# A change to a kernel

A Trainium2 kernel in Tile for eight cores. Each change is traced through the code before it is run; then its result is given, and at the end why.

## The inputs

From the reference program:

~~~python
kernel_name = 'mk_vit_tower_d1_tok_img1024_r4_c116bf'
~~~

The reference program's inputs, by name, type and shape, before any split over the cores:

~~~text
x: bfloat16 [64, 3, 64, 64]
L0_tok_W: bfloat16 [256, 768]
L0_tok_b: bfloat16 [256]
L0_tok_pos_emb: bfloat16 [16, 256]
L0_attn_W_q: bfloat16 [256, 256]
L0_attn_W_dkv: bfloat16 [256, 64]
L0_attn_W_uk: bfloat16 [64, 256]
L0_attn_W_uv: bfloat16 [64, 256]
L0_attn_W_o: bfloat16 [256, 256]
L0_attn_ln_gamma: bfloat16 [64]
L0_attn_ln_beta: bfloat16 [64]
L0_ffn_gate_w: bfloat16 [8, 256]
L0_ffn_gate_bias: bfloat16 [8]
L0_ffn_w1: bfloat16 [8, 256, 256]
L0_ffn_w3: bfloat16 [8, 256, 256]
L0_ffn_w2: bfloat16 [8, 256, 256]
L0_ffn_sw1: bfloat16 [512, 256]
L0_ffn_sw3: bfloat16 [512, 256]
L0_ffn_sw2: bfloat16 [256, 512]
~~~

## The kernel

This version passes the check below.

~~~python
from contextlib import ExitStack
import numpy as np
import ml_dtypes
import concourse.tile as tile
from concourse import mybir
from concourse.replica_groups import PhysicalAddress, get_dma_mask_from_physical, logical_to_physical_core_id
BF = mybir.dt.bfloat16
F32 = mybir.dt.float32
AF = mybir.ActivationFunctionType
ALU = mybir.AluOpType
AX = mybir.AxisListType
ALL = ("core_a", "core_b", "hbm")
GROUP = [list(range(8))]
def input_shard_spec():
    return {
        "x": (ALL, None, None, None),
        "L0_ffn_w1": (ALL, None, None),
        "L0_ffn_w3": (ALL, None, None),
        "L0_ffn_w2": (ALL, None, None),
        "L0_ffn_sw1": (ALL, None),
        "L0_ffn_sw3": (ALL, None),
        "L0_ffn_sw2": (ALL, None),
    }
def host_constants():
    p = np.arange(128)
    posel = np.zeros((32, 128))
    posel[:16] = np.arange(16)[:, None] == p[None, :] % 16
    posel[16] = 1.0
    causal = np.zeros((32, 64))
    kk = np.arange(64) % 16
    causal[:16] = np.where(kk[None, :] <= np.arange(16)[:, None], 0.0, -1e30)
    cb = np.concatenate([posel, causal], axis=1).astype(ml_dtypes.bfloat16)
    half = 8
    inv = 1.0 / 10000.0 ** (np.arange(half) / half)
    d = p % 16
    ang = np.arange(16)[None, :] * inv[d % half][:, None]
    cos = np.cos(ang)
    sin = np.sin(ang) * np.where(d < half, -1.0, 1.0)[:, None]
    parity = ((p[:, None] // 16) % 2) == np.arange(2)[None, :]
    cf = np.concatenate([cos, sin, parity], axis=1).astype(np.float32)
    return cb, cf
def kernel(tc: tile.TileContext, ins: dict, outs: list) -> None:
    nc = tc.nc
    out = outs[0]
    cb_h, cf_h = host_constants()
    cb_d = nc.inline_tensor(cb_h, name="const_bf")
    cf_d = nc.inline_tensor(cf_h, name="const_f32")
    V, A, P, mm = nc.vector, nc.scalar, nc.gpsimd, nc.tensor.matmul
    ENG = mybir.EngineType
    with (
        tc.sbuf_pool(name="sb", bufs=1) as sb,
        tc.sbuf_pool(name="wk", bufs=2) as wk,
        tc.psum_pool(name="ph", bufs=1) as ph,
        tc.manual_schedule(engines={ENG.PE, ENG.DVE, ENG.Activation, ENG.Pool}),
    ):
        def T(shape, name, dt=BF):
            return sb.tile(shape, dt, name=name)
        def ps_t(shape):
            return pm.tile(shape, BF, name="tp", tag="mm")
        def ps_m(shape=(128, 512)):
            return pm.tile(list(shape), F32, name="mm", tag="mm")
        stage = ExitStack()
        late = tc.psum_pool(name="pm1", bufs=3)
        pm1 = late.__enter__()
        pm = pm0 = stage.enter_context(tc.psum_pool(name="pm0", bufs=4))
        cb = T([32, 192], "cb")
        ident_t = T([128, 128], "ident")
        identf = T([128, 128], "identf", F32)
        cf = T([128, 34], "cf", F32)
        eps = T([128, 1], "eps", F32)
        wz = T([128, 512], "wz")
        xs = T([96, 16, 4, 16], "xs")
        pb = T([17, 256], "pb")
        wq = T([128, 2, 256], "wq")
        wd = T([128, 2, 64], "wd")
        wukv = T([64, 2, 256], "wukv")
        wo = T([128, 2, 256], "wo")
        gb = T([64, 2], "gb")
        gw = T([8, 256], "gw")
        gbias = T([128, 8], "gbias")
        s13 = T([128, 256], "s13")
        s2 = T([32, 512], "s2")
        dma, dmc = nc.sync.dma_start, nc.gpsimd.dma_start
        V.memset(wz[:], 0.0)
        V.memset(eps[:], 1e-5)
        avg = T([128, 128], "avg")
        V.memset(avg[:], 1.0 / 256)
        VE = T([128, 8, 2, 2, 16], "VE")
        E = T([128, 2, 288], "E")
        V.memset(VE[:], 0.0)
        V.memset(E[:], 0.0)
        ya = T([128, 7, 256], "ya")
        V.memset(ya[:], 0.0)
        OE = T([128, 2, 32], "OE")
        V.memset(OE[:], 0.0)
        for i in range(2):
            V.memset(OE[:, i, i * 16:(i + 1) * 16], 1.0)
        wT = T([128, 6, 256], "wT")
        mine = [T([128, 512], "mine%d" % i) for i in range(3)] + [T([128, 128], "mine3")]
        A.preload_act_table_set("natural_log_exp_and_others")
        dmc(out=cb[:], in_=cb_d[:, :])
        P.memset(ident_t[:], 1.0)
        P.affine_select(out=ident_t[:], in_=ident_t[:], pattern=[[-1, 128]], compare_op=ALU.is_equal, fill=0.0, base=0, channel_multiplier=1)
        dmc(out=pb[0:16, :], in_=ins["L0_tok_pos_emb"][:, :])
        dmc(out=pb[16:17, :], in_=ins["L0_tok_b"][:].unsqueeze(0))
        dmc(out=wd[:], in_=ins["L0_attn_W_dkv"].rearrange("(a p) f -> p a f", p=128))
        dma(out=xs[:], in_=ins["x"].rearrange("b c (ph i) (pw j) -> (b c ph) i pw j", i=16, j=16))
        nc.sync.dma_start_transpose(out=wT[:], in_=ins["L0_tok_W"][:, :])
        dma(out=wq[:], in_=ins["L0_attn_W_q"].rearrange("(a p) f -> p a f", p=128))
        wtr = lambda m, n: nc.sync.dma_start_transpose(out=m[:].rearrange("p (k o) -> p k o", k=2), in_=ins["L0_ffn_" + n].rearrange("e o i -> (e o) i"))
        wtr(mine[0], "w1")
        dma(out=s13[0:64, :], in_=ins["L0_ffn_sw1"][:, :])
        dma(out=s13[64:128, :], in_=ins["L0_ffn_sw3"][:, :])
        wtr(mine[1], "w3")
        dma(out=s2[:], in_=ins["L0_ffn_sw2"][:, :])
        wtr(mine[2], "w2")
        dma(out=wo[:], in_=ins["L0_attn_W_o"].rearrange("(a p) f -> p a f", p=128))
        dma(out=gbias[:], in_=ins["L0_ffn_gate_bias"][:].unsqueeze(0).to_broadcast([128, 8]))
        dmc(out=wukv[:, 0, :], in_=ins["L0_attn_W_uk"][:, :])
        wqr = T([128, 2, 256], "wqr")
        wukr = T([64, 256], "wukr")
        q4 = lambda t: t.rearrange("p (h s d) -> p h s d", s=2, d=8)
        dmc(out=gb[:, 0:1], in_=ins["L0_attn_ln_gamma"][:].unsqueeze(1))
        dmc(out=gb[:, 1:2], in_=ins["L0_attn_ln_beta"][:].unsqueeze(1))
        dmc(out=cf[:], in_=cf_d[:, :])
        for s in range(2):
            P.tensor_copy(q4(wukr[:])[:, :, s, :], q4(wukv[:, 0, :])[:, :, 1 - s, :])
        dmc(out=wukv[:, 1, :], in_=ins["L0_attn_W_uv"][:, :])
        dmc(out=gw[:], in_=ins["L0_ffn_gate_w"][:, :])
        gbf = T([64, 2], "gbf", F32)
        P.tensor_copy(gbf[:], gb[:])
        P.tensor_copy(identf[:], ident_t[:])
        ident = ident_t[:]
        posel = cb[0:17, 0:128]
        selq = cb[0:16, 0:128]
        causal = cb[0:16, 128:192]
        cs = cf[:, 0:32].rearrange("p (r t) -> p r t", r=2)
        par = cf[:, 32:34]
        def warm(n, cols=128):
            w = pm1.tile([128, 512], F32, name="mm", tag="mm")
            for _ in range(n):
                mm(w[:, 0:cols], lhsT=wz[:, 0:128], rhs=wz[:, 0:cols], start=True, stop=True)
        warm(22)
        xq = T([96, 4, 16, 16], "xq")
        xT_p = [ps_t([128, 3, 4, 8, 4]) for _ in range(2)]
        for ih in range(2):
            V.tensor_copy(xq[:].rearrange("p w i j -> p i w j")[:, ih * 8:ih * 8 + 8], xs[:, ih * 8:ih * 8 + 8])
            for pw in range(4):
                nc.tensor.transpose(xT_p[ih][:, :, pw].rearrange("p c b h -> p b c h"),
                                    xq[:, pw, ih * 8:(ih + 1) * 8, :].rearrange("p i j -> p (i j)"), ident[0:96, 0:96])
        xT = [T([128, 3, 32, 4], "xT%d" % i) for i in range(2)]
        for e, i in ((V.tensor_copy, 0), (A.copy, 1)):
            e(xT[i][:], xT_p[i][:].rearrange("p c w b h -> p c (b h) w"))
        h = ph.tile([128, 256], F32, name="h")
        def hmm(kt):
            mm(h[:], lhsT=xT[kt % 2][:, kt // 2].rearrange("p a b -> p (a b)"), rhs=wT[:, kt], start=kt == 0, stop=kt == 5, skip_group_check=True)
        f2 = lambda t: t.rearrange("p a b -> p (a b)")
        warm(5)
        for kt in (0, 2, 4):
            hmm(kt)
        mm(h[:], lhsT=posel, rhs=pb[:], start=False, stop=False, skip_group_check=True)
        for kt in (1, 3, 5):
            hmm(kt)
        ad_p = ps_m()
        for k in range(2):
            mm(ad_p[:, 0:64], lhsT=avg[:], rhs=wd[:, k], start=k == 0, stop=k == 1)
        wdc = T([128, 2, 64], "wdc")
        V.tensor_tensor(out=wdc[:], in0=wd[:], in1=ad_p[:, 0:64].unsqueeze(1).to_broadcast([128, 2, 64]), op=ALU.subtract)
        av_p = ps_m()
        for k in range(2):
            mm(av_p[:, 0:256], lhsT=avg[:], rhs=wq[:, k], start=k == 0, stop=k == 1, skip_group_check=True)
        def stats(src):
            st = wk.tile([128, 6], F32, name="st", tag="st")
            mv = wk.tile([128, 2], F32, name="mv", tag="mv")
            V.bn_stats(out=st[:], in_=src)
            V.bn_aggr(out=mv[:], in_=st[:])
            return mv
        def rstd(mv, e=eps):
            ls = wk.tile([128, 1], F32, name="ls", tag="ls")
            rs = wk.tile([128, 1], F32, name="rs", tag="rs")
            A.activation(out=ls[:], in_=mv[:, 1:2], func=AF.Ln, bias=e[:])
            A.activation(out=rs[:], in_=ls[:], func=AF.Exp, scale=-0.5)
            return rs
        def norm(out, src, mv, rs):
            V.tensor_scalar(out=out, in0=src, scalar1=mv[:, 0:1], scalar2=rs[:], op0=ALU.subtract, op1=ALU.mult)
        mine_s = T([128, 4, 64], "mine_s")
        gwT = T([128, 2, 8], "gwT")
        ngs = T([128, 8], "ngs", F32)
        hb = T([128, 256], "hb")
        A.copy(hb[:], h[:])
        av = T([128, 256], "av", F32)
        A.copy(av[:], av_p[:, 0:256])
        wqc = T([128, 2, 256], "wqc")
        for k in range(2):
            P.tensor_tensor(out=wqc[:, k], in0=wq[:, k], in1=av[:], op=ALU.subtract)
        for k in range(2):
            for sw in range(2):
                P.tensor_copy(q4(wqr[:, k, :])[:, :, sw, :], q4(wqc[:, k, :])[:, :, 1 - sw, :])
        s_p = ps_t([128, 2, 128])
        for k in range(2):
            nc.tensor.transpose(s_p[:, k], s13[:, k * 128:(k + 1) * 128], ident)
        hb_p = ps_t([128, 2, 128])
        for k in range(2):
            nc.tensor.transpose(hb_p[:, k], hb[:, k * 128:(k + 1) * 128], ident)
        hbT = T([128, 2, 128], "hbT")
        V.tensor_copy(hbT[:], hb_p[:])
        lat = ps_m()
        for k in range(2):
            mm(lat[:, 0:64], lhsT=hbT[:, k], rhs=wdc[:, k, :], start=k == 0, stop=k == 1)
        st1, stl, mv1, mvl = T([128, 6], "st1", F32), T([128, 6], "stl", F32), T([128, 2], "mv1", F32), T([128, 2], "mvl", F32)
        V.bn_stats(out=st1[:], in_=hb[:])
        V.bn_stats(out=stl[:], in_=lat[:, 0:64])
        V.bn_aggr(out=mv1[:], in_=st1[:])
        V.bn_aggr(out=mvl[:], in_=stl[:])
        eps2, ls1, lsl, rs1, rsl = [T([128, 1], n, F32) for n in ("eps2", "ls1", "lsl", "rs1", "rsl")]
        V.tensor_scalar(out=eps2[:], in0=mv1[:, 1:2], scalar1=1e-5, scalar2=1e-10, op0=ALU.mult, op1=ALU.add)
        A.activation(out=ls1[:], in_=mv1[:, 1:2], func=AF.Ln, bias=eps[:])
        A.activation(out=lsl[:], in_=mvl[:, 1:2], func=AF.Ln, bias=eps2[:])
        A.activation(out=rs1[:], in_=ls1[:], func=AF.Exp, scale=-0.5)
        A.activation(out=rsl[:], in_=lsl[:], func=AF.Exp, scale=-0.5)
        A.copy(f2(mine_s[:]), f2(s_p[:]))
        rs_p = ps_m()
        mm(rs_p[:, 0:128], lhsT=rs1[:].to_broadcast([128, 128]), rhs=identf[:], start=True, stop=True)
        csq = T([128, 2, 8, 16], "csq", F32)
        V.tensor_tensor(out=csq[:], in0=rs_p[:, 0:128].rearrange("p (b t) -> p b t", t=16).unsqueeze(1).to_broadcast([128, 2, 8, 16]),
                        in1=cs.unsqueeze(2).to_broadcast([128, 2, 8, 16]), op=ALU.mult)
        q_p = ps_m()
        for hg in range(2):
            for r, w in enumerate((wqc, wqr)):
                o = (r * 2 + hg) * 128
                for k in range(2):
                    mm(q_p[:, o:o + 128], lhsT=w[:, k, hg * 128:(hg + 1) * 128], rhs=hbT[:, k], start=k == 0, stop=k == 1)
        ev1, ev3, ev2 = [T([128, 8, 512], "ev%d" % i) for i in range(3)]
        evs2 = T([128, 8, 128], "evs2")
        every_s = T([128, 4, 8, 64], "every_s")
        parts = [(e[:], m[:], "R p f -> S p R f") for e, m in zip((ev1, ev3, ev2, evs2), mine)]
        parts.insert(2, (every_s[:], mine_s[:], "R p k i -> S p k R i"))
        tq = T([128, 2, 2, 128], "tq")
        v3 = lambda t: t.rearrange("p (a t) -> p a t", t=16)
        v4 = lambda t: t.rearrange("p (r a t) -> p r a t", r=2, t=16)
        bcs = lambda n: cs.unsqueeze(2).to_broadcast([128, 2, n, 16])
        qv = q_p[:].rearrange("p (r g t) -> p r g t", r=2, g=2)
        bc1 = lambda r: csq[:, r].rearrange("p b t -> p (b t)").unsqueeze(1).to_broadcast([128, 2, 128])
        latn = T([128, 64], "latn")
        norm(latn[:], lat[:, 0:64], mvl, rsl)
        V.tensor_tensor(out=tq[:, 0], in0=qv[:, 0], in1=bc1(0), op=ALU.mult)
        pm = pm1
        l_p = ps_t([64, 128])
        nc.tensor.transpose(l_p[:], latn[:], ident)
        latT = T([64, 128], "latT")
        qT = T([128, 256], "qT")
        V.tensor_scalar(out=latT[:], in0=l_p[:], scalar1=gbf[:, 0:1], scalar2=gbf[:, 1:2], op0=ALU.mult, op1=ALU.add)
        V.tensor_tensor(out=tq[:, 1], in0=qv[:, 1], in1=bc1(1), op=ALU.mult)
        V.tensor_tensor(out=qT[:], in0=tq[:, 0].rearrange("p g t -> p (g t)"), in1=tq[:, 1].rearrange("p g t -> p (g t)"), op=ALU.add)
        k_p = [ps_m(), ps_m()]
        for hg in range(2):
            for r, w in enumerate((wukv[:, 0, :], wukr[:])):
                mm(k_p[hg][:, r * 128:r * 128 + 128], lhsT=w[:, hg * 128:(hg + 1) * 128], rhs=latT[:], start=True, stop=True)
        v_p = ps_m()
        mm(v_p[:, 0:256], lhsT=latT[:], rhs=wukv[:, 1, :], start=True, stop=True)
        warm(4)
        QE = T([128, 16, 2, 16], "QE")
        for i in range(2):
            A.activation(out=QE[:, :, i, :], in_=v3(qT[:]), func=AF.Copy, scale=par[:, i:i + 1])
        for i in range(2):
            A.copy(VE[:, :, i, i, :], v_p[:, 0:256].rearrange("p (g i t) -> p g i t", i=2, t=16)[:, :, i, :])
        tk = T([128, 2, 2, 128], "tk")
        kT = T([128, 2, 8, 16], "kT")
        kv = [t[:, 0:256].rearrange("p (r a t) -> p r a t", r=2, t=16) for t in k_p]
        for hg in range(2):
            V.tensor_tensor(out=tk[:, :, hg].rearrange("p r (a t) -> p r a t", t=16), in0=kv[hg], in1=bcs(8), op=ALU.mult)
        for hg in range(2):
            V.tensor_tensor(out=kT[:, hg].rearrange("p b t -> p (b t)"), in0=tk[:, 0, hg], in1=tk[:, 1, hg], op=ALU.add)
        stage.close()
        pq = stage.enter_context(tc.psum_pool(name="pq1", bufs=1))
        S = pq.tile([128, 4, 512], F32, name="S", tag="quad")
        for hp in range(4):
            mm(S[:, hp, 0:64], lhsT=selq, rhs=causal, start=True, stop=False, skip_group_check=True)
        mx = T([128, 2, 4, 2], "mx", F32)
        sm = T([128, 2, 4, 2, 16], "sm", F32)
        PX = T([128, 2, 2, 4, 32], "PX")
        bk = lambda t: t.unsqueeze(3).to_broadcast([128, 4, 2, 16])
        Sv = [S[:, :, hg * 32:hg * 32 + 32].rearrange("p c (g k) -> p c g k", k=16) for hg in range(2)]
        HG = range(2)
        for hg in HG:
            for b in range(8):
                for hp in range(4):
                    r, c, o = 32 * hp, 32 * (b // 2), hg * 32 + (b % 2) * 16
                    mm(S[c:c + 32, hp, o:o + 16], lhsT=QE[r:r + 32, hg * 8 + b].rearrange("p i t -> p (i t)"), rhs=kT[r:r + 32, hg, b, :],
                       start=False, stop=True, tile_position=(r, c), skip_group_check=True)
        m_p = ps_t([128, 512])
        for k in range(4):
            nc.tensor.transpose(m_p[:, k * 32:(k + 1) * 32], s2[:, k * 128:(k + 1) * 128], ident[0:32, 0:32])
        for hg in HG:
            V.tensor_reduce(out=mx[:, hg], in_=Sv[hg], axis=AX.X, op=ALU.max)
        for hg in HG:
            V.tensor_tensor(out=sm[:, hg], in0=Sv[hg], in1=bk(mx[:, hg]), op=ALU.subtract)
            dst = E[:, hg].rearrange("p (i s) -> p i s", i=2)[:, :, 0:128].rearrange("p i (c z k) -> p c i z k", z=2, k=16)[:, :, :, 0]
            A.activation(out=dst, in_=sm[:, hg], func=AF.Exp, scale=0.25)
        A.copy(mine[3][:], m_p[:, 0:128])
        with tc.collective(replica_groups=GROUP, shared_outs=[p[0] for p in parts], sems=5) as cc:
            incs = [cc.remote_dma_broadcast_einops(o, m, remote_sem=r, repeat=pat) for (o, m, pat), r in zip(parts, cc.sems)]
            for (o, m, pat), r, n in zip(parts, cc.sems, incs):
                cc.wait_inc(r, n, acquire=[o])
        warm(12)
        for hg in HG:
            V.transpose(out=PX[:, hg].rearrange("p i c t -> p (i c t)"), in_=E[:, hg, 0:256])
        gw_p = ps_t([128, 2, 8])
        for k in range(2):
            nc.tensor.transpose(gw_p[:, k], gw[:, k * 128:(k + 1) * 128], ident[0:8, 0:8])
        A.copy(gwT[:], gw_p[:])
        gs_p = ps_m()
        for k in range(2):
            mm(gs_p[:, 0:8], lhsT=avg[:], rhs=gwT[:, k], start=k == 0, stop=k == 1)
        A.activation(out=ngs[:], in_=gs_p[:, 0:8], func=AF.Copy, scale=-256.0)
        o_p = pq.tile([128, 4, 512], F32, name="o_p", tag="quad")
        oT = [T([128, 4, 32], "oT%d" % i) for i in range(2)]
        oS = [T([128, 4, 32], "oS%d" % i, F32) for i in range(2)]
        def av(hg):
            for i in range(2):
                for hp in range(4):
                    for j in range(4):
                        r, c, o = 32 * j, 32 * hp, hg * 32
                        mm(o_p[c:c + 32, j, o:o + 32], lhsT=VE[r:r + 32, hg * 4 + hp, i].rearrange("p i t -> p (i t)"),
                           rhs=PX[r:r + 32, hg, :, hp, i * 16:(i + 1) * 16], start=i == 0, stop=i == 1, tile_position=(r, c), skip_group_check=True)
        av(0)
        for i in range(2):
            for hp in range(4):
                for j in range(4):
                    r, c = 32 * j, 32 * hp
                    mm(o_p[c:c + 32, j, 64:128], lhsT=OE[r:r + 32, i], rhs=PX[r:r + 32, :, :, hp, i * 16:(i + 1) * 16],
                       start=i == 0, stop=i == 1, tile_position=(r, c), skip_group_check=True)
        av(1)
        for hg in HG:
            A.activation(out=oS[hg][:], in_=o_p[:, :, 64 + hg * 32:96 + hg * 32], func=AF.Ln)
        for hg in HG:
            A.activation(out=oS[hg][:], in_=oS[hg][:], func=AF.Exp, scale=-1.0)
        for hg in HG:
            V.tensor_tensor(out=oT[hg][:], in0=o_p[:, :, hg * 32:hg * 32 + 32], in1=oS[hg][:], op=ALU.mult)
        for hg in HG:
            mm(h[:], lhsT=oT[hg][:].rearrange("p j t -> p (j t)"), rhs=wo[:, hg, :], start=False, stop=hg == 1, skip_group_check=True)
        stage.close()
        pf = stage.enter_context(tc.psum_pool(name="pf", bufs=1))
        mv2 = stats(h[:])
        warm(12)
        hf = T([128, 2, 128], "hf", F32)
        A.copy(hf[:].rearrange("p a b -> p (a b)"), h[:])
        hT_p = pm.tile([128, 2, 128], F32, name="mm", tag="mm")
        for k in range(2):
            nc.tensor.transpose(hT_p[:, k], hf[:, k], identf[:])
        rs2 = rstd(mv2)
        A.preload_act_table_set("silu_and_others")
        x2 = T([128, 256], "x2")
        x2T = T([128, 2, 128], "x2T")
        norm(x2[:], h[:], mv2, rs2)
        warm(5)
        x2_p = ps_t([128, 2, 128])
        for k in range(2):
            nc.tensor.transpose(x2_p[:, k], x2[:, k * 128:(k + 1) * 128], ident)
        hi = T([128, 2, 128], "hi")
        lo = T([128, 2, 128], "lo")
        V.tensor_copy(hi[:], hT_p[:])
        V.tensor_copy(x2T[:], x2_p[:])
        V.tensor_tensor(out=lo[:], in0=hT_p[:], in1=hi[:], op=ALU.subtract)
        rsh = T([128, 1], "rsh", F32)
        V.tensor_scalar(out=rsh[:], in0=rs2[:], scalar1=0.5, scalar2=None, op0=ALU.mult)
        fa = [[pf.tile([128, 512], F32, name="f%d%d" % (i, j)) for j in range(2)] for i in range(2)]
        hu = [T([128, 512], "hu%d" % c) for c in range(5)]
        hg_ = [T([128, 512], "hg%d" % c) for c in range(4)] + [hu[4]]
        us = [T([128, 512], "us%d" % c) for c in range(5)]
        GB = [T([128, 512], "GB%d" % i) for i in range(2)]
        slot = {0: 0, 1: 1, 2: 0, 3: 1, 4: 0}
        def ab(c, parts=(0, 1)):
            for which in parts:
                for blk in range(4):
                    for k in range(2):
                        if c == 4:
                            lw = every_s[:, k * 2 + which, 2 * blk:2 * blk + 2, :].rearrange("p r i -> p (r i)")
                        else:
                            o = k * 256 + (blk % 2) * 128
                            lw = (ev1, ev3)[which][:, 2 * c + blk // 2, o:o + 128]
                        mm(fa[slot[c]][which][:, blk * 128:(blk + 1) * 128], lhsT=lw, rhs=x2T[:, k, :], start=k == 0, stop=k == 1)
        def silu(c):
            A.activation(out=us[c][:], in_=fa[slot[c]][0][:], func=AF.Silu)
        def prod(c):
            V.tensor_tensor(out=hu[c][:], in0=us[c][:], in1=fa[slot[c]][1][:], op=ALU.mult)
        def gate(c, eng):
            e4 = lambda t: t.rearrange("p (e i t) -> p e i t", e=2, i=2)
            eng.tensor_tensor(out=e4(hg_[c][:]), in0=e4(hu[c][:]), in1=GB[c // 2][:, (c % 2) * 256:(c % 2) * 256 + 256].rearrange("p (e t) -> p e t", e=2).unsqueeze(2).to_broadcast([128, 2, 2, 128]), op=ALU.mult)
        def w2(c):
            for blk in range(4):
                if c == 4:
                    rw, o = evs2[:, :, blk * 32:(blk + 1) * 32], h[:].rearrange("p (r d) -> p r d", r=8)
                else:
                    k = (blk % 2) * 256
                    rw, o = ev2[:, 2 * c + blk // 2, k:k + 256], h[:]
                mm(o, lhsT=hg_[c][:, blk * 128:(blk + 1) * 128], rhs=rw, start=False, stop=blk == 3, skip_group_check=True)
        ab(0, (0,))
        silu(0)
        lg = ps_m()
        for n, t in enumerate((hi, lo)):
            for k in range(2):
                mm(lg[:, 0:8], lhsT=t[:, k, :], rhs=gwT[:, k, :], start=n + k == 0, stop=n + k == 2)
        ab(0, (1,))
        R = lambda n, w=8: T([128, w], n, F32)
        lc, lm, ls, th, de, ex, sg, sbi, top, G = R("lc"), R("lm", 1), R("ls"), R("th"), R("de"), R("ex"), R("sg"), R("sbi"), R("top"), T([128, 8], "G")
        se, re = R("se", 1), R("re", 1)
        V.scalar_tensor_tensor(out=lc[:], in0=ngs[:], scalar=mv2[:, 0:1], in1=lg[:, 0:8], op0=ALU.mult, op1=ALU.add)
        V.tensor_reduce(out=lm[:], in_=lc[:], axis=AX.X, op=ALU.max)
        V.tensor_scalar(out=ls[:], in0=lc[:], scalar1=lm[:], scalar2=None, op0=ALU.subtract)
        A.activation(out=th[:], in_=ls[:], func=AF.Tanh, scale=rsh[:])
        prod(0)
        ab(1)
        silu(1)
        V.tensor_scalar(out=de[:], in0=th[:], scalar1=-1.0, scalar2=1.0, op0=ALU.mult, op1=ALU.add)
        V.reciprocal(de[:], de[:])
        V.scalar_tensor_tensor(out=ex[:], in0=th[:], scalar=1.0, in1=de[:], op0=ALU.add, op1=ALU.mult)
        V.tensor_reduce(out=se[:], in_=ex[:], axis=AX.X, op=ALU.add)
        ab(2)
        prod(1)
        silu(2)
        V.scalar_tensor_tensor(out=sbi[:], in0=gbias[:], scalar=se[:], in1=ex[:], op0=ALU.mult, op1=ALU.add)
        V.reciprocal(re[:], se[:])
        V.max(out=top[:], in_=sbi[:])
        V.tensor_scalar(out=sg[:], in0=ex[:], scalar1=re[:], scalar2=None, op0=ALU.mult)
        V.scalar_tensor_tensor(out=G[:], in0=sbi[:], scalar=top[:, 1:2], in1=sg[:], op0=ALU.is_ge, op1=ALU.mult)
        ab(3)
        prod(2)
        silu(3)
        for j in range(2):
            g4 = ps_m()
            for e in range(4):
                mm(g4[:, e * 128:(e + 1) * 128], lhsT=G[:, j * 4 + e:j * 4 + e + 1].to_broadcast([128, 128]), rhs=ident, start=True, stop=True)
            A.copy(GB[j][:], g4[:])
        ab(4)
        silu(4)
        prod(3)
        gate(0, V)
        w2(0)
        gate(1, V)
        w2(1)
        gate(2, V)
        w2(2)
        gate(3, V)
        w2(3)
        prod(4)
        w2(4)
        y = T([128, 256], "y")
        A.copy(y[:], h[:])
        rows = out.rearrange("b t d -> (b t) d").rearrange("(r p) d -> p r d", p=128)
        nc.sync.dma_start(out=rows[:, 0], in_=y[:])
        with tc.collective(replica_groups=GROUP, shared_outs=[ya[:]], sems=1) as cc:
            for arm in tc.SwitchCoreId([ENG.Pool], n=128):
                rank = arm.logical % 8
                chip = [logical_to_physical_core_id(arm.logical - rank + r, arm.node_id_4, trn_type="TRN2") for r in range(8)]
                masks = [get_dma_mask_from_physical(src, chip[0]) for src in chip]
                if rank == 0:
                    cc.wait_entry_barrier(synchronizes=[ya[:]])
                    cc.wait_inc(cc.sems[0], sum(m.bit_count() for m in masks[1:]), acquire=[ya[:]])
                else:
                    pa = PhysicalAddress.from_phys(chip[0])
                    cc.remote_dma(ya[:, rank - 1], y[:], remote_sem=cc.sems[0], pid=pa.pnc, routing_id=pa.rid,
                                  dma_engine_mask=masks[rank])
        nc.sync.dma_start(out=rows[:, 1:8], in_=ya[:])
        stage.close()
        late.__exit__(None, None, None)
~~~

## The check

Each version is built for the chip and then run in the instruction-level simulator with its race detector on. The run must end, and the outputs must be finite and agree with the reference within bounds. A version can fail by a data race, a semaphore race, a deadlock, NaN or inf, wrong values, a read of memory that it has not written, or a refusal by the build. The simulator fills memory that was never written with NaN and refuses most reads of bytes that still belong to an earlier tile. Tile gives a tile its slot at its first write; tiles of one tag take their slots in the order in which the code first writes them, while other ready work may be reordered; a deadlock over slots is found when the kernel is built.

## Change 1, to the kernel above

~~~diff
--- before.py
+++ after.py
@@ -89,12 +89,15 @@
         E = T([128, 2, 288], "E")
         V.memset(VE[:], 0.0)
         V.memset(E[:], 0.0)
-        ya = T([128, 7, 256], "ya")
-        V.memset(ya[:], 0.0)
         OE = T([128, 2, 32], "OE")
         V.memset(OE[:], 0.0)
         for i in range(2):
             V.memset(OE[:, i, i * 16:(i + 1) * 16], 1.0)
+        navg = T([128, 128], "navg")
+        V.memset(navg[:], -1.0 / 256)
+        ya = T([128, 7, 256], "ya")
+        V.memset(ya[:], 0.0)
+        cen = T([128, 128], "cen")
         wT = T([128, 6, 256], "wT")
         mine = [T([128, 512], "mine%d" % i) for i in range(3)] + [T([128, 128], "mine3")]
         A.preload_act_table_set("natural_log_exp_and_others")
@@ -108,11 +111,12 @@
         nc.sync.dma_start_transpose(out=wT[:], in_=ins["L0_tok_W"][:, :])
         dma(out=wq[:], in_=ins["L0_attn_W_q"].rearrange("(a p) f -> p a f", p=128))
         wtr = lambda m, n: nc.sync.dma_start_transpose(out=m[:].rearrange("p (k o) -> p k o", k=2), in_=ins["L0_ffn_" + n].rearrange("e o i -> (e o) i"))
+        dma(out=gw[:], in_=ins["L0_ffn_gate_w"][:, :])
         wtr(mine[0], "w1")
         dma(out=s13[0:64, :], in_=ins["L0_ffn_sw1"][:, :])
         dma(out=s13[64:128, :], in_=ins["L0_ffn_sw3"][:, :])
+        dma(out=s2[:], in_=ins["L0_ffn_sw2"][:, :])
         wtr(mine[1], "w3")
-        dma(out=s2[:], in_=ins["L0_ffn_sw2"][:, :])
         wtr(mine[2], "w2")
         dma(out=wo[:], in_=ins["L0_attn_W_o"].rearrange("(a p) f -> p a f", p=128))
         dma(out=gbias[:], in_=ins["L0_ffn_gate_bias"][:].unsqueeze(0).to_broadcast([128, 8]))
@@ -123,24 +127,27 @@
         dmc(out=gb[:, 0:1], in_=ins["L0_attn_ln_gamma"][:].unsqueeze(1))
         dmc(out=gb[:, 1:2], in_=ins["L0_attn_ln_beta"][:].unsqueeze(1))
         dmc(out=cf[:], in_=cf_d[:, :])
+        dmc(out=wukv[:, 1, :], in_=ins["L0_attn_W_uv"][:, :])
         for s in range(2):
             P.tensor_copy(q4(wukr[:])[:, :, s, :], q4(wukv[:, 0, :])[:, :, 1 - s, :])
-        dmc(out=wukv[:, 1, :], in_=ins["L0_attn_W_uv"][:, :])
-        dmc(out=gw[:], in_=ins["L0_ffn_gate_w"][:, :])
+        for k in range(2):
+            for s in range(2):
+                P.tensor_copy(q4(wqr[:, k, :])[:, :, s, :], q4(wq[:, k, :])[:, :, 1 - s, :])
         gbf = T([64, 2], "gbf", F32)
-        P.tensor_copy(gbf[:], gb[:])
-        P.tensor_copy(identf[:], ident_t[:])
         ident = ident_t[:]
         posel = cb[0:17, 0:128]
         selq = cb[0:16, 0:128]
         causal = cb[0:16, 128:192]
         cs = cf[:, 0:32].rearrange("p (r t) -> p r t", r=2)
         par = cf[:, 32:34]
-        def warm(n, cols=128):
-            w = pm1.tile([128, 512], F32, name="mm", tag="mm")
+        def bank():
+            return pm1.tile([128, 512], F32, name="mm", tag="mm")
+        def warm(n, w=None, cols=128):
+            w = bank() if w is None else w
             for _ in range(n):
                 mm(w[:, 0:cols], lhsT=wz[:, 0:128], rhs=wz[:, 0:cols], start=True, stop=True)
-        warm(22)
+        w0 = bank()
+        warm(20, w0)
         xq = T([96, 4, 16, 16], "xq")
         xT_p = [ps_t([128, 3, 4, 8, 4]) for _ in range(2)]
         for ih in range(2):
@@ -155,7 +162,9 @@
         def hmm(kt):
             mm(h[:], lhsT=xT[kt % 2][:, kt // 2].rearrange("p a b -> p (a b)"), rhs=wT[:, kt], start=kt == 0, stop=kt == 5, skip_group_check=True)
         f2 = lambda t: t.rearrange("p a b -> p (a b)")
-        warm(5)
+        warm(3, w0)
+        V.tensor_tensor(out=cen[:], in0=ident, in1=navg[:], op=ALU.add)
+        V.tensor_copy(identf[:], ident)
         for kt in (0, 2, 4):
             hmm(kt)
         mm(h[:], lhsT=posel, rhs=pb[:], start=False, stop=False, skip_group_check=True)
@@ -163,12 +172,9 @@
             hmm(kt)
         ad_p = ps_m()
         for k in range(2):
-            mm(ad_p[:, 0:64], lhsT=avg[:], rhs=wd[:, k], start=k == 0, stop=k == 1)
-        wdc = T([128, 2, 64], "wdc")
-        V.tensor_tensor(out=wdc[:], in0=wd[:], in1=ad_p[:, 0:64].unsqueeze(1).to_broadcast([128, 2, 64]), op=ALU.subtract)
-        av_p = ps_m()
-        for k in range(2):
-            mm(av_p[:, 0:256], lhsT=avg[:], rhs=wq[:, k], start=k == 0, stop=k == 1, skip_group_check=True)
+            mm(ad_p[:, 0:64], lhsT=navg[:], rhs=wd[:, k], start=k == 0, stop=k == 1)
+        nad = T([128, 64], "nad")
+        V.tensor_copy(nad[:], ad_p[:, 0:64])
         def stats(src):
             st = wk.tile([128, 6], F32, name="st", tag="st")
             mv = wk.tile([128, 2], F32, name="mv", tag="mv")
@@ -188,53 +194,53 @@
         ngs = T([128, 8], "ngs", F32)
         hb = T([128, 256], "hb")
         A.copy(hb[:], h[:])
-        av = T([128, 256], "av", F32)
-        A.copy(av[:], av_p[:, 0:256])
-        wqc = T([128, 2, 256], "wqc")
-        for k in range(2):
-            P.tensor_tensor(out=wqc[:, k], in0=wq[:, k], in1=av[:], op=ALU.subtract)
-        for k in range(2):
-            for sw in range(2):
-                P.tensor_copy(q4(wqr[:, k, :])[:, :, sw, :], q4(wqc[:, k, :])[:, :, 1 - sw, :])
-        s_p = ps_t([128, 2, 128])
-        for k in range(2):
-            nc.tensor.transpose(s_p[:, k], s13[:, k * 128:(k + 1) * 128], ident)
+        warm(6, w0)
         hb_p = ps_t([128, 2, 128])
         for k in range(2):
             nc.tensor.transpose(hb_p[:, k], hb[:, k * 128:(k + 1) * 128], ident)
         hbT = T([128, 2, 128], "hbT")
         V.tensor_copy(hbT[:], hb_p[:])
+        warm(4, w0)
         lat = ps_m()
         for k in range(2):
-            mm(lat[:, 0:64], lhsT=hbT[:, k], rhs=wdc[:, k, :], start=k == 0, stop=k == 1)
+            for j, w in enumerate((wd[:, k, :], nad[:])):
+                mm(lat[:, 0:64], lhsT=hbT[:, k], rhs=w, start=k + j == 0, stop=k + j == 2)
+        hc_p = ps_m()
+        for k in range(2):
+            for j in range(2):
+                mm(hc_p[:, k * 128:(k + 1) * 128], lhsT=(cen if j == k else navg)[:], rhs=hbT[:, j], start=j == 0, stop=j == 1)
+        hcT = T([128, 2, 128], "hcT")
+        A.copy(f2(hcT[:]), hc_p[:, 0:256])
+        t_p = pm1.tile([128, 512], BF, name="tp", tag="mm")
+        for k in range(2):
+            nc.tensor.transpose(t_p[:, k * 128:(k + 1) * 128], s13[:, k * 128:(k + 1) * 128], ident)
+        for k in range(2):
+            nc.tensor.transpose(t_p[:, 256 + k * 8:264 + k * 8], gw[:, k * 128:(k + 1) * 128], ident[0:8, 0:8])
+        A.copy(f2(mine_s[:]), t_p[:, 0:256])
+        A.copy(f2(gwT[:]), t_p[:, 256:272])
         st1, stl, mv1, mvl = T([128, 6], "st1", F32), T([128, 6], "stl", F32), T([128, 2], "mv1", F32), T([128, 2], "mvl", F32)
         V.bn_stats(out=st1[:], in_=hb[:])
         V.bn_stats(out=stl[:], in_=lat[:, 0:64])
         V.bn_aggr(out=mv1[:], in_=st1[:])
         V.bn_aggr(out=mvl[:], in_=stl[:])
-        eps2, ls1, lsl, rs1, rsl = [T([128, 1], n, F32) for n in ("eps2", "ls1", "lsl", "rs1", "rsl")]
+        eps2, rs1, rsl = [T([128, 1], n, F32) for n in ("eps2", "rs1", "rsl")]
         V.tensor_scalar(out=eps2[:], in0=mv1[:, 1:2], scalar1=1e-5, scalar2=1e-10, op0=ALU.mult, op1=ALU.add)
-        A.activation(out=ls1[:], in_=mv1[:, 1:2], func=AF.Ln, bias=eps[:])
-        A.activation(out=lsl[:], in_=mvl[:, 1:2], func=AF.Ln, bias=eps2[:])
-        A.activation(out=rs1[:], in_=ls1[:], func=AF.Exp, scale=-0.5)
-        A.activation(out=rsl[:], in_=lsl[:], func=AF.Exp, scale=-0.5)
-        A.copy(f2(mine_s[:]), f2(s_p[:]))
+        P.tensor_scalar(out=rs1[:], in0=mv1[:, 1:2], scalar1=1e-5, scalar2=-0.5, op0=ALU.add, op1=ALU.pow)
+        P.tensor_scalar(out=rsl[:], in0=mvl[:, 1:2], scalar1=eps2[:], scalar2=-0.5, op0=ALU.add, op1=ALU.pow)
+        P.tensor_copy(gbf[:], gb[:])
         rs_p = ps_m()
         mm(rs_p[:, 0:128], lhsT=rs1[:].to_broadcast([128, 128]), rhs=identf[:], start=True, stop=True)
-        csq = T([128, 2, 8, 16], "csq", F32)
-        V.tensor_tensor(out=csq[:], in0=rs_p[:, 0:128].rearrange("p (b t) -> p b t", t=16).unsqueeze(1).to_broadcast([128, 2, 8, 16]),
-                        in1=cs.unsqueeze(2).to_broadcast([128, 2, 8, 16]), op=ALU.mult)
         q_p = ps_m()
         for hg in range(2):
-            for r, w in enumerate((wqc, wqr)):
+            for r, w in enumerate((wq, wqr)):
                 o = (r * 2 + hg) * 128
                 for k in range(2):
-                    mm(q_p[:, o:o + 128], lhsT=w[:, k, hg * 128:(hg + 1) * 128], rhs=hbT[:, k], start=k == 0, stop=k == 1)
+                    mm(q_p[:, o:o + 128], lhsT=w[:, k, hg * 128:(hg + 1) * 128], rhs=hcT[:, k], start=k == 0, stop=k == 1)
         ev1, ev3, ev2 = [T([128, 8, 512], "ev%d" % i) for i in range(3)]
         evs2 = T([128, 8, 128], "evs2")
         every_s = T([128, 4, 8, 64], "every_s")
-        parts = [(e[:], m[:], "R p f -> S p R f") for e, m in zip((ev1, ev3, ev2, evs2), mine)]
-        parts.insert(2, (every_s[:], mine_s[:], "R p k i -> S p k R i"))
+        parts = [(e[:], m[:], "R p f -> S p R f") for e, m in zip((ev1, ev3, evs2, ev2), (mine[0], mine[1], mine[3], mine[2]))]
+        parts.insert(0, (every_s[:], mine_s[:], "R p k i -> S p k R i"))
         tq = T([128, 2, 2, 128], "tq")
         v3 = lambda t: t.rearrange("p (a t) -> p a t", t=16)
         v4 = lambda t: t.rearrange("p (r a t) -> p r a t", r=2, t=16)
@@ -243,14 +249,23 @@
         bc1 = lambda r: csq[:, r].rearrange("p b t -> p (b t)").unsqueeze(1).to_broadcast([128, 2, 128])
         latn = T([128, 64], "latn")
         norm(latn[:], lat[:, 0:64], mvl, rsl)
-        V.tensor_tensor(out=tq[:, 0], in0=qv[:, 0], in1=bc1(0), op=ALU.mult)
+        csq = T([128, 2, 8, 16], "csq", F32)
+        V.tensor_tensor(out=csq[:], in0=rs_p[:, 0:128].rearrange("p (b t) -> p b t", t=16).unsqueeze(1).to_broadcast([128, 2, 8, 16]),
+                        in1=cs.unsqueeze(2).to_broadcast([128, 2, 8, 16]), op=ALU.mult)
         pm = pm1
         l_p = ps_t([64, 128])
         nc.tensor.transpose(l_p[:], latn[:], ident)
+        for k in range(4):
+            nc.tensor.transpose(t_p[:, 272 + k * 32:304 + k * 32], s2[:, k * 128:(k + 1) * 128], ident[0:32, 0:32])
+        for k in range(2):
+            mm(rs_p[:, 128:136], lhsT=avg[:], rhs=gwT[:, k], start=k == 0, stop=k == 1)
         latT = T([64, 128], "latT")
         qT = T([128, 256], "qT")
-        V.tensor_scalar(out=latT[:], in0=l_p[:], scalar1=gbf[:, 0:1], scalar2=gbf[:, 1:2], op0=ALU.mult, op1=ALU.add)
-        V.tensor_tensor(out=tq[:, 1], in0=qv[:, 1], in1=bc1(1), op=ALU.mult)
+        A.activation(out=latT[:], in_=l_p[:], func=AF.Identity, scale=gbf[:, 0:1], bias=gbf[:, 1:2])
+        A.copy(mine[3][:], t_p[:, 272:400])
+        A.activation(out=ngs[:], in_=rs_p[:, 128:136], func=AF.Copy, scale=-256.0)
+        for r in range(2):
+            V.tensor_tensor(out=tq[:, r], in0=qv[:, r], in1=bc1(r), op=ALU.mult)
         V.tensor_tensor(out=qT[:], in0=tq[:, 0].rearrange("p g t -> p (g t)"), in1=tq[:, 1].rearrange("p g t -> p (g t)"), op=ALU.add)
         k_p = [ps_m(), ps_m()]
         for hg in range(2):
@@ -288,16 +303,12 @@
                     r, c, o = 32 * hp, 32 * (b // 2), hg * 32 + (b % 2) * 16
                     mm(S[c:c + 32, hp, o:o + 16], lhsT=QE[r:r + 32, hg * 8 + b].rearrange("p i t -> p (i t)"), rhs=kT[r:r + 32, hg, b, :],
                        start=False, stop=True, tile_position=(r, c), skip_group_check=True)
-        m_p = ps_t([128, 512])
-        for k in range(4):
-            nc.tensor.transpose(m_p[:, k * 32:(k + 1) * 32], s2[:, k * 128:(k + 1) * 128], ident[0:32, 0:32])
         for hg in HG:
             V.tensor_reduce(out=mx[:, hg], in_=Sv[hg], axis=AX.X, op=ALU.max)
         for hg in HG:
             V.tensor_tensor(out=sm[:, hg], in0=Sv[hg], in1=bk(mx[:, hg]), op=ALU.subtract)
             dst = E[:, hg].rearrange("p (i s) -> p i s", i=2)[:, :, 0:128].rearrange("p i (c z k) -> p c i z k", z=2, k=16)[:, :, :, 0]
             A.activation(out=dst, in_=sm[:, hg], func=AF.Exp, scale=0.25)
-        A.copy(mine[3][:], m_p[:, 0:128])
         with tc.collective(replica_groups=GROUP, shared_outs=[p[0] for p in parts], sems=5) as cc:
             incs = [cc.remote_dma_broadcast_einops(o, m, remote_sem=r, repeat=pat) for (o, m, pat), r in zip(parts, cc.sems)]
             for (o, m, pat), r, n in zip(parts, cc.sems, incs):
@@ -305,14 +316,6 @@
         warm(12)
         for hg in HG:
             V.transpose(out=PX[:, hg].rearrange("p i c t -> p (i c t)"), in_=E[:, hg, 0:256])
-        gw_p = ps_t([128, 2, 8])
-        for k in range(2):
-            nc.tensor.transpose(gw_p[:, k], gw[:, k * 128:(k + 1) * 128], ident[0:8, 0:8])
-        A.copy(gwT[:], gw_p[:])
-        gs_p = ps_m()
-        for k in range(2):
-            mm(gs_p[:, 0:8], lhsT=avg[:], rhs=gwT[:, k], start=k == 0, stop=k == 1)
-        A.activation(out=ngs[:], in_=gs_p[:, 0:8], func=AF.Copy, scale=-256.0)
         o_p = pq.tile([128, 4, 512], F32, name="o_p", tag="quad")
         oT = [T([128, 4, 32], "oT%d" % i) for i in range(2)]
         oS = [T([128, 4, 32], "oS%d" % i, F32) for i in range(2)]
@@ -352,8 +355,8 @@
         A.preload_act_table_set("silu_and_others")
         x2 = T([128, 256], "x2")
         x2T = T([128, 2, 128], "x2T")
-        norm(x2[:], h[:], mv2, rs2)
-        warm(5)
+        norm(x2[:], hf[:].rearrange("p a b -> p (a b)"), mv2, rs2)
+        warm(3)
         x2_p = ps_t([128, 2, 128])
         for k in range(2):
             nc.tensor.transpose(x2_p[:, k], x2[:, k * 128:(k + 1) * 128], ident)
@@ -367,9 +370,10 @@
         fa = [[pf.tile([128, 512], F32, name="f%d%d" % (i, j)) for j in range(2)] for i in range(2)]
         hu = [T([128, 512], "hu%d" % c) for c in range(5)]
         hg_ = [T([128, 512], "hg%d" % c) for c in range(4)] + [hu[4]]
+        ORDER = (4, 0, 1, 2, 3)
         us = [T([128, 512], "us%d" % c) for c in range(5)]
         GB = [T([128, 512], "GB%d" % i) for i in range(2)]
-        slot = {0: 0, 1: 1, 2: 0, 3: 1, 4: 0}
+        slot = {4: 0, 0: 1, 1: 2, 2: 0, 3: 1}
         def ab(c, parts=(0, 1)):
             for which in parts:
                 for blk in range(4):
@@ -395,13 +399,13 @@
                     k = (blk % 2) * 256
                     rw, o = ev2[:, 2 * c + blk // 2, k:k + 256], h[:]
                 mm(o, lhsT=hg_[c][:, blk * 128:(blk + 1) * 128], rhs=rw, start=False, stop=blk == 3, skip_group_check=True)
-        ab(0, (0,))
-        silu(0)
+        ab(4, (0,))
+        silu(4)
         lg = ps_m()
         for n, t in enumerate((hi, lo)):
             for k in range(2):
                 mm(lg[:, 0:8], lhsT=t[:, k, :], rhs=gwT[:, k, :], start=n + k == 0, stop=n + k == 2)
-        ab(0, (1,))
+        ab(4, (1,))
         R = lambda n, w=8: T([128, w], n, F32)
         lc, lm, ls, th, de, ex, sg, sbi, top, G = R("lc"), R("lm", 1), R("ls"), R("th"), R("de"), R("ex"), R("sg"), R("sbi"), R("top"), T([128, 8], "G")
         se, re = R("se", 1), R("re", 1)
@@ -409,42 +413,43 @@
         V.tensor_reduce(out=lm[:], in_=lc[:], axis=AX.X, op=ALU.max)
         V.tensor_scalar(out=ls[:], in0=lc[:], scalar1=lm[:], scalar2=None, op0=ALU.subtract)
         A.activation(out=th[:], in_=ls[:], func=AF.Tanh, scale=rsh[:])
-        prod(0)
-        ab(1)
-        silu(1)
+        prod(4)
+        ab(0)
+        silu(0)
         V.tensor_scalar(out=de[:], in0=th[:], scalar1=-1.0, scalar2=1.0, op0=ALU.mult, op1=ALU.add)
         V.reciprocal(de[:], de[:])
         V.scalar_tensor_tensor(out=ex[:], in0=th[:], scalar=1.0, in1=de[:], op0=ALU.add, op1=ALU.mult)
         V.tensor_reduce(out=se[:], in_=ex[:], axis=AX.X, op=ALU.add)
-        ab(2)
-        prod(1)
-        silu(2)
+        fa.append([bank(), bank()])
+        ab(1)
+        prod(0)
+        silu(1)
         V.scalar_tensor_tensor(out=sbi[:], in0=gbias[:], scalar=se[:], in1=ex[:], op0=ALU.mult, op1=ALU.add)
         V.reciprocal(re[:], se[:])
         V.max(out=top[:], in_=sbi[:])
         V.tensor_scalar(out=sg[:], in0=ex[:], scalar1=re[:], scalar2=None, op0=ALU.mult)
         V.scalar_tensor_tensor(out=G[:], in0=sbi[:], scalar=top[:, 1:2], in1=sg[:], op0=ALU.is_ge, op1=ALU.mult)
-        ab(3)
-        prod(2)
-        silu(3)
+        ab(2)
+        prod(1)
+        silu(2)
+        w2(4)
         for j in range(2):
             g4 = ps_m()
             for e in range(4):
                 mm(g4[:, e * 128:(e + 1) * 128], lhsT=G[:, j * 4 + e:j * 4 + e + 1].to_broadcast([128, 128]), rhs=ident, start=True, stop=True)
             A.copy(GB[j][:], g4[:])
-        ab(4)
-        silu(4)
-        prod(3)
+        ab(3)
+        silu(3)
+        prod(2)
         gate(0, V)
         w2(0)
         gate(1, V)
         w2(1)
         gate(2, V)
         w2(2)
+        prod(3)
         gate(3, V)
         w2(3)
-        prod(4)
-        w2(4)
         y = T([128, 256], "y")
         A.copy(y[:], h[:])
         rows = out.rearrange("b t d -> (b t) d").rearrange("(r p) d -> p r d", p=128)
~~~

### Trace

1. The hunks, in order.
- Constants: `navg` (-1/256) and `cen` are added in SBUF; `ya` moves later.
- Loads: `gw` moves to the sync queue, `s2` moves ahead of `w3`, and `wukv[:, 1, :]` moves ahead of the `wukr` copies.
- Pool: `wqr` is copied from `wq` directly; `gbf` moves later; `identf` goes to DVE.
- `warm` takes an optional tile; `w0` holds one pm1 bank for several warms.
- `ad_p` uses `navg`; `nad` replaces `wdc`; `av` and `wqc` go.
- `hc_p`/`hcT` centre the activations; `t_p` (pm1) gathers the s13, gw and s2 transposes.
- `rs1`/`rsl` are computed by Pool `pow`; `latT` by ACT Identity; the gate sum goes to `rs_p[:, 128:136]`.
- The collective's `parts` are reordered.
- Tail: `x2` reads `hf`; chunk order becomes 4,0,1,2,3; a third `fa` pair comes from pm1; `w2(4)` and `prod(3)` move.

2. Is the latent algebra the same? `ad_p` sums navg.T @ wd[:, k] over k = 0,1, so each row holds minus the 256-row mean. `lat` adds hbT[k].T @ wd[:, k] and hbT[k].T @ nad, giving the sum of h·(wd − mean). Start is `k + j == 0`, met only at (0,0); stop is `k + j == 2`, met only at (1,1). All four matmuls name cols 0:64, so this is one group of four, and the value matches the removed `wdc` form.

3. Is q still centred? For k=0 the terms are cen.T @ hbT[0] and navg.T @ hbT[1]: hbT[0] minus the 256-channel mean. For k=1, j=0 uses navg and j=1 uses cen. `cen` has diagonal 255/256, exact in bf16, and off-diagonal -1/256, exact. The k=1 start clears the bank's bits, but the k=0 group has already stopped, and clearing leaves data alone per the Trainium skill's PSUM page. `q_p` then multiplies `wq` and `wqr` by `hcT`, so the uncentred weights agree.

4. Who writes the new operands? `cen` reads `ident` (Pool `affine_select`) and `navg` (DVE memset), both earlier in the code. `identf` is copied before its first reader, the `rs_p` matmul. `wqr` was allocated just above `q4`, and all of it is written by four copies (k, s). `hcT` is 256 columns from `hc_p[:, 0:256]`. `gbf` is written on Pool before the Identity that reads it. The deleted names `av` (tile), `wqc`, `wdc`, `ls1`, `lsl`, `m_p`, `gw_p` have no remaining readers; `def av` comes later under its own definition. `avg` is still memset and used.

5. Is Pool `tensor_scalar` with add then pow legal and right? Its operands are SBUF: `mv1[:, 1:2]`, `mvl[:, 1:2]`, `eps2[:]`, so the no-PSUM rule holds. The result is (var + eps)^-0.5, with eps 1e-5 for `rs1` and `eps2` for `rsl`, equal to the former exp(-0.5·ln). `eps2` = 1e-5·var + 1e-10 is positive, so the base is positive and no NaN arises. The Trainium skill does not say whether Pool has pow; this remains a small residual doubt.

6. Is ACT Identity legal for `latT`? It takes scale and bias as [64,1] fp32 SBUF columns of `gbf`, and reads bf16 PSUM into bf16 SBUF. The skill's ScalarE page lists identity as a filler in every table set, which covers it beside Ln and Exp.

7. `t_p` layout, 512 bf16 in one bank: s13 at 0:256, gw at 256:272, s2 at 272:400 (k=3 is 368:400). All starts and widths are even, so transposes fill whole words. ACT reads 0:256 and 256:272 before PE writes 272 onward in program order, and 272:400 after; Tile orders same-bank pairs within one tile. Every range read has been written.

8. pm0 slots (4): xT0, xT1, ad, hb; then lat takes xT0's, hc xT1's, rs ad's, q hb's. The releases are the xT copies, `nad` and `hbT`, all earlier than the waiting writer and none needing it. After closing, S needs lat (`latn`), hc (`hcT`), rs (`csq`, `ngs`) and q (`tq`): all precede S.

9. Could `rs_p[:, 128:136]` stall or collide? PE reaches it after `l_p`, which needs `latn`; DVE then runs `csq`, which needs only the earlier `rs_p` write and `cf`. PE waits for `csq`, DVE needs nothing later from PE there. Its start clears bits while columns 0:128 are already consumed.

10. pm1 slots (3): w0, t_p, l_p. k_p[0] waits for w0, whose last write is `warm(4, w0)`, earlier on PE. k_p[1] and v_p need the slots of l_p, read by `latT`, and t_p, last read by the `mine[3]` copy. Both ACT reads come before anything that needs k or v. `warm(4)` then waits on `tk` for hg=0, which needs k_p[0], `cs` and earlier DVE work only. No cycle.

11. Late pm1: warm(12), hT_p, warm(3), x2_p, lg, bank, bank, g4, g4. At `ab(1)` the two banks need hT_p and x2_p released (`hi`, `lo`, `x2T`) and lg if needed (`lc`); these DVE reads all come before `prod(4)` and depend on PE work already issued. g4 for j=0 takes lg's slot if the banks took the other two. g4 for j=1 takes whichever frees first; the banks' readers `silu(1)`, `prod(1)` and the copy of GB[0] are all earlier. That closes the deadlock question.

12. `fa` reuse: chunk 4 slot 0, 0 slot 1, 1 slot 2 (`fa.append` before `ab(1)`), 2 slot 0, 3 slot 1. `ab(2)` overwrites slot 0 after `silu(4)` and `prod(4)`; `ab(3)` overwrites slot 1 after `silu(0)`, `prod(0)`. Banks are 4 (pf) + 3 + 1 = 8.

13. Does `w2(4)` before the gates break `h`? Its operand `hu[4]` comes from `prod(4)`; the write to `h` follows `hf` and `stats`, and `norm` now reads `hf`, an fp32 copy. All w2 calls use start=False, so order only permutes a sum. `gate(3)` follows `prod(3)`, and `gate(2)` follows `prod(2)`.

14. Collective: the pairs are (every_s, mine_s), (ev1, mine0), (ev3, mine1), (evs2, mine3), (ev2, mine2). Shapes match 64/512/512/128/512. Sems and waits zip over the same list. `mine_s` and `mine[3]` are now written earlier. All ranks make the same change.

15. SBUF: navg 256, cen 256, hcT 512, nad 128 bytes come in; wdc 256, av 1024, wqc 1024 go out. Usage falls.

16. Nothing found fails. The riskiest access is the pm1 pair taken in `fa.append([bank(), bank()])`, closed by `lc`, `x2T` and `lo` preceding it without needing later PE work. The remaining doubt is Pool `pow` at the build. A pass is expected.

Verdict before the run: it passes the check (chance of passing: 88 in 100).

### Result

The version was refused by the build.

~~~text
AssertionError: tensor_scalar on nc.gpsimd: op0=add and op1=pow must each be one of bypass, add, subtract, mult, max, min, is_equal, is_gt, is_ge, is_le, is_lt, the Pool engine's TENSOR_SCALAR op set (neuron-cc: NCC_IXCG966 "Instruction engine check failed (Pool)"; a bit-vector op pair is a Vector-engine-only form there, NCC_IBIR766). not_equal and the bit-vector ops run on nc.vector.tensor_scalar; divide, pow, mod and abs_max on neither engine's tensor_scalar
~~~

## Trying a fix

The message says that `tensor_scalar` on `nc.gpsimd` takes neither `pow` nor a divide; `op0=add` is in the printed set and `op1=pow` is not. Two added lines use that pair, those writing `rs1` and `rsl`. The message does not say which one was reached, but both break the rule. Step 5 left exactly this open. The last sentence excludes `nc.vector.tensor_scalar` too, so moving the lines to DVE would not help. A repair must supply (var + eps)^-0.5 in both tiles by another route. The removed ACT route does: Ln with bias `eps` or `eps2`, then Exp with scale -0.5. It needs `ls1` and `lsl` back. No other printed line uses `pow`.

~~~diff
--- before.py
+++ after.py
@@ -224,8 +224,10 @@
         V.bn_aggr(out=mv1[:], in_=st1[:])
         V.bn_aggr(out=mvl[:], in_=stl[:])
-        eps2, rs1, rsl = [T([128, 1], n, F32) for n in ("eps2", "rs1", "rsl")]
+        eps2, ls1, lsl, rs1, rsl = [T([128, 1], n, F32) for n in ("eps2", "ls1", "lsl", "rs1", "rsl")]
         V.tensor_scalar(out=eps2[:], in0=mv1[:, 1:2], scalar1=1e-5, scalar2=1e-10, op0=ALU.mult, op1=ALU.add)
-        P.tensor_scalar(out=rs1[:], in0=mv1[:, 1:2], scalar1=1e-5, scalar2=-0.5, op0=ALU.add, op1=ALU.pow)
-        P.tensor_scalar(out=rsl[:], in0=mvl[:, 1:2], scalar1=eps2[:], scalar2=-0.5, op0=ALU.add, op1=ALU.pow)
+        A.activation(out=ls1[:], in_=mv1[:, 1:2], func=AF.Ln, bias=eps[:])
+        A.activation(out=lsl[:], in_=mvl[:, 1:2], func=AF.Ln, bias=eps2[:])
+        A.activation(out=rs1[:], in_=ls1[:], func=AF.Exp, scale=-0.5)
+        A.activation(out=rsl[:], in_=lsl[:], func=AF.Exp, scale=-0.5)
         P.tensor_copy(gbf[:], gb[:])
         rs_p = ps_m()
~~~

No Pool `pow` remains, and the four ACT lines were in the passing kernel. They now queue behind the copies to `hcT`, `mine_s` and `gwT`, whose PE producers need neither `rs1` nor `rsl`, so no cycle arises. The two fp32 columns add 8 bytes of data per partition, before padding. The refusal stopped the build, so a fault in the long tail of the change may still be hidden, such as the reordered chunks or the `pm1` slots; the recount finds none. Chance of passing: 86 in 100.

The patched version passed the check.

The run confirms that the patched version builds and passes the simulator's check; it was not run on a chip. The patch cures the fault by removing both refused instructions. It gives up one part of the change, the move of `rs1` and `rsl` to Pool: four ACT instructions return, and ACT issues them behind the copies to `hcT`, `mine_s` and `gwT`. The rest of the change stays. No other printed line needs mending.

## Why change 1 failed

The rule that decides the case comes from the builder and is stated in its message: an ALU op is legal only for particular instructions of an engine. Operands in SBUF and a positive base do not make `op1=ALU.pow` legal in a Pool `tensor_scalar`. Before the change these values came from `AF.Ln` and `AF.Exp` on ACT, so this op table was not asked about a power. Values, slots and waits play no part in the refusal.

On a chip. The build refuses this version, so no program exists and nothing reaches a chip.

The trace in hindsight. Step 5 went wrong. It checked memory and sign, called the legality of the op "a small residual doubt", and step 16 still forecast a pass. The printed change showed the signal: no line of the version before uses `ALU.pow`, and that version reached the same value by `AF.Ln` and `AF.Exp` on ACT. The op list itself stands only in the message, so a reader needed to know the builder's table.

Step 15 left out `ls1` and `lsl`, which change 1 also removes, 4 bytes each per partition; its conclusion that usage falls stands, and still does in the patched version, where both are back.

Step 11 lists "warm(12), hT_p, warm(3), x2_p, lg, bank, bank" and then says that the two banks need `hT_p` and `x2_p` released. It does not trace which slot each of these tiles takes, so the exact slots were not established. The patched version keeps those lines, built and passed.

To carry over. When a change moves arithmetic to another engine, check each ALU op against what that engine's particular instruction accepts. An op that no line of the passing version uses needs proof that it is legal before a pass is forecast.
